# Layer-1 kernel-bank aggregation moved to split fp16 with a three-part attention operand, and the tail order of the layer-1 gate work on VectorE and TensorE

A Trainium2 kernel in raw Bass, reviewed for correctness before it was run.

## The reference

~~~python
import numpy as np
import jax
import jax.numpy as jnp
def _softmax(x, axis=-1):
    return jax.nn.softmax(x, axis=axis)
def _gelu(x):
    return jax.nn.gelu(x, approximate=True)
def _silu(x):
    return jax.nn.silu(x)
def _sigmoid(x):
    return jax.nn.sigmoid(x)
def _layernorm(x, axis=-1, eps=1e-05):
    m = jnp.mean(x, axis=axis, keepdims=True)
    v = jnp.var(x, axis=axis, keepdims=True)
    return (x - m) / jnp.sqrt(v + eps)
def _scatter_add(tgt, idx, src, axis=0):
    return tgt.at[idx].add(src)
def _segment_sum(src, seg, n):
    return jax.ops.segment_sum(src, seg, n)
kernel_name = 'mk_adaln_ffn_d2_seqx_r4_bd82c9'
def setup_inputs(seed: int=0):
    np.random.seed(seed)
    _w = jnp.asarray
    def _rec_inputs():
        import jax
        import jax.numpy as jnp
        _rk = jax.random.key(seed)
        x = -0.000125 + 0.9999 * jax.random.normal(jax.random.fold_in(_rk, 1), (64, 64, 1024), jnp.float32)
        _lenS = 64 - jax.random.randint(jax.random.fold_in(_rk, 7), (64,), 0, max(1, 64 // 4) + 1, jnp.int32)
        _lenS2 = 64 - jax.random.randint(jax.random.fold_in(_rk, 8), (64,), 0, max(1, 64 // 4) + 1, jnp.int32)
        cond_128 = 0.0061147 + 1.02565 * jax.random.normal(jax.random.fold_in(_rk, 11), (64, 128), jnp.float32)
        fside_S_0 = -0.022604 + 0.987366 * jax.random.normal(jax.random.fold_in(_rk, 12), (64,), jnp.float32)
        return (x, cond_128, fside_S_0)
    x, cond_128, fside_S_0 = _rec_inputs()
    def _L0_cond_setup():
        import jax, jax.numpy as jnp
        import numpy as np
        from jax import lax
        N, C_IN, L = (32, 64, 1024)
        C_OUT, K, GROUPS = (64, 9, 4)
        C_DIM, PAD, STRIDE = (128, 4, 1)
        key = jax.random.key(seed)
        k1, k2, k3, k4, k5 = jax.random.split(key, 5)
        x = jax.random.normal(k1, (N, C_IN, L), dtype=jnp.float32)
        c = jax.random.normal(k2, (N, C_DIM), dtype=jnp.float32)
        weight = jax.random.normal(k3, (C_OUT, C_IN // GROUPS, K), dtype=jnp.float32)
        c_weight = jax.random.normal(k4, (C_OUT, C_DIM), dtype=jnp.float32)
        bias = jax.random.normal(k5, (C_OUT,), dtype=jnp.float32)
        return {'x': x, 'c': c, 'weight': weight, 'c_weight': c_weight, 'bias': bias}
    _L0_cond_all = _L0_cond_setup()
    _L0_cond_in = {k: v for k, v in _L0_cond_all.items() if k in ('weight', 'c_weight')}
    del _L0_cond_all
    def _L0_ffn_setup():
        import jax, jax.numpy as jnp
        import numpy as np
        B, S, D, O, E, R = (2, 1024, 1024, 1024, 8, 16)
        TOP_K = 2
        SCALING = 32.0 / 16.0
        key = jax.random.key(seed)
        k = jax.random.split(key, 6)
        x = jax.random.normal(k[0], (B, S, D), dtype=jnp.float32)
        W_base = jax.random.normal(k[1], (O, D), dtype=jnp.float32) * 0.02
        b_base = jax.random.normal(k[2], (O,), dtype=jnp.float32) * 0.02
        W_router = jax.random.normal(k[3], (E, D), dtype=jnp.float32) * 0.01
        lora_A = jax.random.normal(k[4], (E, R, D), dtype=jnp.float32) * (1.0 / np.sqrt(D))
        lora_B = jax.random.normal(k[5], (E, O, R), dtype=jnp.float32) * 0.02
        return {'x': x, 'W_base': W_base, 'b_base': b_base, 'W_router': W_router, 'lora_A': lora_A, 'lora_B': lora_B}
    _L0_ffn_all = _L0_ffn_setup()
    _L0_ffn_in = {k: v for k, v in _L0_ffn_all.items() if k in ('W_base', 'b_base', 'W_router', 'lora_A', 'lora_B')}
    del _L0_ffn_all
    def _L1_cond_setup():
        import jax, jax.numpy as jnp
        import numpy as np
        K = 8
        T = 1.0
        D_EMBD = 128
        IN_C = 64
        OUT_C = 64
        BS = 32
        H = 1024
        HID = 128
        key = jax.random.key(seed)
        ks = jax.random.split(key, 10)
        s = lambda fan_in: 1.0 / np.sqrt(fan_in)
        return {'x': jax.random.normal(ks[0], (BS, IN_C, H), dtype=jnp.float32), 'embedding': jax.random.normal(ks[1], (BS, D_EMBD), dtype=jnp.float32), 'W0': jax.random.normal(ks[2], (D_EMBD, HID), dtype=jnp.float32) * s(D_EMBD), 'b0': jnp.zeros((HID,), dtype=jnp.float32), 'W1': jax.random.normal(ks[3], (HID, HID), dtype=jnp.float32) * s(HID), 'b1': jnp.zeros((HID,), dtype=jnp.float32), 'W2': jax.random.normal(ks[4], (HID, K), dtype=jnp.float32) * s(HID), 'b2': jnp.zeros((K,), dtype=jnp.float32), 'weight': jax.random.normal(ks[5], (K, OUT_C, IN_C, 1), dtype=jnp.float32) * s(IN_C), 'bias_k': jax.random.normal(ks[6], (K, OUT_C), dtype=jnp.float32) * 0.1}
    _L1_cond_all = _L1_cond_setup()
    _L1_cond_in = {k: v for k, v in _L1_cond_all.items() if k in ('W0', 'b0', 'W1', 'b1', 'W2', 'b2', 'weight', 'bias_k')}
    del _L1_cond_all
    def _L1_ffn_setup():
        import jax, jax.numpy as jnp
        import numpy as np
        B, S, D, O, E, R = (4, 512, 1024, 1024, 8, 16)
        SCALING = 32.0 / 16.0
        MAX_THRESHOLD = 0.125
        key = jax.random.key(seed)
        ks = jax.random.split(key, 8)
        return {'x': jax.random.normal(ks[0], (B, S, D), jnp.float32), 'W_base': jax.random.normal(ks[1], (O, D), jnp.float32) * (1.0 / np.sqrt(D)), 'b_base': jax.random.normal(ks[2], (O,), jnp.float32) * 0.02, 'W_gate': jax.random.normal(ks[3], (E, D), jnp.float32) * (1.0 / np.sqrt(D)), 'W_thr': jax.random.normal(ks[4], (D,), jnp.float32) * (1.0 / np.sqrt(D)), 'b_thr': jax.random.normal(ks[5], (1,), jnp.float32) * 0.02, 'A_w': jax.random.normal(ks[6], (E, R, D), jnp.float32) * (1.0 / np.sqrt(D)), 'B_w': jax.random.normal(ks[7], (E, O, R), jnp.float32) * (1.0 / np.sqrt(R))}
    _L1_ffn_all = _L1_ffn_setup()
    _L1_ffn_in = {k: v for k, v in _L1_ffn_all.items() if k in ('W_base', 'b_base', 'W_gate', 'W_thr', 'b_thr', 'A_w', 'B_w')}
    del _L1_ffn_all
    return {'x': x, 'cond_128': cond_128, 'fside_S_0': fside_S_0, 'L0_cond_weight': _L0_cond_in['weight'], 'L0_cond_c_weight': _L0_cond_in['c_weight'], 'L0_ffn_W_base': _L0_ffn_in['W_base'], 'L0_ffn_b_base': _L0_ffn_in['b_base'], 'L0_ffn_W_router': _L0_ffn_in['W_router'], 'L0_ffn_lora_A': _L0_ffn_in['lora_A'], 'L0_ffn_lora_B': _L0_ffn_in['lora_B'], 'L1_cond_W0': _L1_cond_in['W0'], 'L1_cond_b0': _L1_cond_in['b0'], 'L1_cond_W1': _L1_cond_in['W1'], 'L1_cond_b1': _L1_cond_in['b1'], 'L1_cond_W2': _L1_cond_in['W2'], 'L1_cond_b2': _L1_cond_in['b2'], 'L1_cond_weight': _L1_cond_in['weight'], 'L1_cond_bias_k': _L1_cond_in['bias_k'], 'L1_ffn_W_base': _L1_ffn_in['W_base'], 'L1_ffn_b_base': _L1_ffn_in['b_base'], 'L1_ffn_W_gate': _L1_ffn_in['W_gate'], 'L1_ffn_W_thr': _L1_ffn_in['W_thr'], 'L1_ffn_b_thr': _L1_ffn_in['b_thr'], 'L1_ffn_A_w': _L1_ffn_in['A_w'], 'L1_ffn_B_w': _L1_ffn_in['B_w']}
def reference(x, cond_128, fside_S_0, L0_cond_weight, L0_cond_c_weight, L0_ffn_W_base, L0_ffn_b_base, L0_ffn_W_router, L0_ffn_lora_A, L0_ffn_lora_B, L1_cond_W0, L1_cond_b0, L1_cond_W1, L1_cond_b1, L1_cond_W2, L1_cond_b2, L1_cond_weight, L1_cond_bias_k, L1_ffn_W_base, L1_ffn_b_base, L1_ffn_W_gate, L1_ffn_W_thr, L1_ffn_b_thr, L1_ffn_A_w, L1_ffn_B_w):
    import jax
    import jax.numpy as jnp
    def _L0_cond_ref(x, c, weight, c_weight, bias):
        import jax, jax.numpy as jnp
        import numpy as np
        from jax import lax
        N, C_IN, L = (32, 64, 1024)
        C_OUT, K, GROUPS = (64, 9, 4)
        C_DIM, PAD, STRIDE = (128, 4, 1)
        out = lax.conv_general_dilated(x, weight, window_strides=(STRIDE,), padding=[(PAD, PAD)], dimension_numbers=('NCH', 'OIH', 'NCH'), feature_group_count=GROUPS)
        ctx = jnp.einsum('nd,od->no', c, c_weight)
        out = out + ctx[:, :, None] + bias[None, :, None]
        return out
    def _L0_ffn_ref(x, W_base, b_base, W_router, lora_A, lora_B):
        import jax, jax.numpy as jnp
        import numpy as np
        B, S, D, O, E, R = (2, 1024, 1024, 1024, 8, 16)
        TOP_K = 2
        SCALING = 32.0 / 16.0
        d = x.shape[-1]
        n_experts = W_router.shape[0]
        xf = x.reshape(-1, d)
        logits = xf @ W_router.T
        probs = jax.nn.softmax(logits, axis=-1)
        topk_p, topk_i = jax.lax.top_k(probs, TOP_K)
        topk_p = topk_p / jnp.sum(topk_p, axis=-1, keepdims=True)
        w = jnp.sum(jax.nn.one_hot(topk_i, n_experts, dtype=xf.dtype) * topk_p[..., None], axis=1)
        h = jnp.einsum('td,erd->ter', xf, lora_A)
        lora_out = jnp.einsum('ter,eor,te->to', h, lora_B, w) * SCALING
        base = x @ W_base.T + b_base
        return base + lora_out.reshape(x.shape[:-1] + (W_base.shape[0],))
    def _L1_cond_ref(x, embedding, W0, b0, W1, b1, W2, b2, weight, bias_k):
        import jax, jax.numpy as jnp
        import numpy as np
        K = 8
        T = 1.0
        D_EMBD = 128
        IN_C = 64
        OUT_C = 64
        BS = 32
        H = 1024
        HID = 128
        h = jax.nn.gelu(embedding @ W0 + b0, approximate=False)
        h = jax.nn.gelu(h @ W1 + b1, approximate=False)
        att = jax.nn.softmax((h @ W2 + b2) / T, axis=-1)
        agg_w = jnp.einsum('bk,koi->boi', att, weight[..., 0])
        agg_b = att @ bias_k
        out = jnp.einsum('boi,bih->boh', agg_w, x) + agg_b[:, :, None]
        return out
    def _L1_ffn_ref(x, W_base, b_base, W_gate, W_thr, b_thr, A_w, B_w):
        import jax, jax.numpy as jnp
        import numpy as np
        B, S, D, O, E, R = (4, 512, 1024, 1024, 8, 16)
        SCALING = 32.0 / 16.0
        MAX_THRESHOLD = 0.125
        base = jnp.einsum('bsd,od->bso', x, W_base) + b_base
        xf = x.reshape(-1, D)
        gate = jax.nn.softmax(xf @ W_gate.T, axis=-1)
        thr = jax.nn.sigmoid(xf @ W_thr + b_thr[0]) * MAX_THRESHOLD
        adapted = gate - thr[:, None]
        selected = (adapted >= 0).astype(x.dtype)
        w = adapted * selected
        wsum = jnp.sum(w, axis=-1, keepdims=True)
        wsum = jnp.where(wsum == 0, jnp.ones_like(wsum), wsum)
        w = w / wsum
        h = jnp.einsum('nd,erd->ner', xf, A_w)
        moe = jnp.einsum('ner,ne,eor->no', h, w, B_w) * SCALING
        return base + moe.reshape(base.shape)
    x = x + _L0_ffn_ref(_L0_cond_ref(x, cond_128, L0_cond_weight, L0_cond_c_weight, fside_S_0), L0_ffn_W_base, L0_ffn_b_base, L0_ffn_W_router, L0_ffn_lora_A, L0_ffn_lora_B)
    x = x + _L1_ffn_ref(_L1_cond_ref(x, cond_128, L1_cond_W0, L1_cond_b0, L1_cond_W1, L1_cond_b1, L1_cond_W2, L1_cond_b2, L1_cond_weight, L1_cond_bias_k), L1_ffn_W_base, L1_ffn_b_base, L1_ffn_W_gate, L1_ffn_W_thr, L1_ffn_b_thr, L1_ffn_A_w, L1_ffn_B_w)
    return x
_drawn_inputs = setup_inputs
def setup_inputs(seed=0):
    import zlib
    import numpy as np
    out = dict(_drawn_inputs(seed))
    spreads = {'L1_cond_b0': (0.0, 0.1), 'L1_cond_b1': (0.0, 0.1), 'L1_cond_b2': (0.0, 0.1)}
    factors = {'L0_ffn_b_base': 23.095, 'L1_cond_bias_k': 6.517, 'L1_ffn_b_base': 39.454}
    for name, (base, spread) in spreads.items():
        noise = np.random.default_rng([zlib.crc32(name.encode()), seed]).standard_normal(out[name].shape)
        drawn = base * np.exp(spread * noise) if base else spread * noise
        out[name] = jnp.asarray(drawn.astype(out[name].dtype))
    for name, factor in factors.items():
        out[name] = (out[name] * factor).astype(out[name].dtype)
    return out
~~~

## The kernel before

This version passed the check below.

Parts that the change does not touch are left out, as marked.

~~~python
from contextlib import ExitStack
import concourse.bass as bass
from concourse import mybir
F32 = mybir.dt.float32
F16 = mybir.dt.float16
ALU = mybir.AluOpType
ACT = mybir.ActivationFunctionType
AX = mybir.AxisListType
P = 128
NB, CH, L = 64, 64, 1024
D = CH * 2
TILES = NB // 2
KT = L // P
PH = 8
NGRP, CG, TAPS = 4, 16, 9
NNG = 2 * NGRP
BLK = L // PH + 1
BLKP = BLK + 1
EXP, RANK = 8, 16
ER = EXP * RANK
CD, HID, NK = 128, 128, 8
HALF = L // 2
G0W, G1W = ER + EXP, ER + EXP + 1
WROW = 1168
STAGES = 4
S_CONV = 4.0
S_W = 1024.0
S_AGG = 64.0
S_HW = 2.0 / S_W
PSUM0 = 1.0 / (S_CONV * S_W)
PSUM1 = 1.0 / S_W
TINY = 1.1754944e-38
MAX_THR = 0.125
def wait(eng, sem, n):
    if isinstance(n, int) and n <= 0:
        return
    eng.wait_ge(sem, n)
class Step:
    def __init__(self, j, off, known=None):
        self.j, self.off, self.known = j, off, known
    def tile(self, d=0):
# ... lines 42 to 46 left out
    def there(self, d=0):
        return self.known is not None or 0 <= self.tile(d) < TILES
    def is_tile(self, n, d=0):
        return self.known is None and self.tile(d) == n
def pipeline(eng, body, loop_to, reach):
# ... lines 52 to 54 left out
    with eng.Fori(2, loop_to) as j:
        known = {n: j * 2 + n for n in range(reach[0], reach[1] + 1)}
        for count in known.values():
            eng.compute_val(count)
        for off in (0, 1):
            body(Step(j, off, known))
    for j in range(loop_to, TILES // 2 + 1):
        for off in (0, 1):
            body(Step(j, off))
def adaln_ffn(nc, x, cond_t, fside, conv_w, w_l0, lora_b0, b_l0, mlp_w, mlp_b2, kern_w, kern_b,
              w_l1, lora_b1, b_l1, b_thr, out):
    with ExitStack() as ctx:
        def sb(name, shape, dt=F32, stack=ctx):
            return stack.enter_context(nc.sbuf_tensor(name, shape, dt))
        def sem(name):
            return ctx.enter_context(nc.semaphore(name))
        w0 = sb("w0", [P, KT, 2, WROW], F16)
        bh = [sb(f"b{i}h", [P, L], F16) for i in range(2)]
        bl = [sb(f"b{i}l", [P, L], F16) for i in range(2)]
        toep_h = sb("toep_h", [P, 2 * PH, CH], F16)
        toep_l = sb("toep_l", [P, 2 * PH, CH], F16)
        ctxb = sb("ctxb", [P, NB * CH])
        aggb = sb("aggb", [P, NB * CH])
        agg_t = sb("agg_t", [P, TILES, CH])
        row16 = sb("row16", [P, 2, CH], F16)
        brow = [sb(f"brow{i}", [P, L]) for i in range(2)]
        ident = sb("ident", [P, P])
        sel = sb("sel", [P, NB], F16)
        tie = sb("tie", [P, EXP, EXP])
        bthr = sb("bthr", [P, 1])
# ... lines 85 to 98 left out
        aggh = sb("aggh", [P, D], F16)
        aggl = sb("aggl", [P, D], F16)
        stage = sb("stage", [P, STAGES - 1, WROW])
        lg = sb("lg", [P, EXP + 1])
# ... lines 103 to 110 left out
        winv = sb("winv", [P, 2])
        thr = sb("thr", [P, 1])
        hw = sb("hw", [P, ER])
        hwh = sb("hwh", [P, D], F16)
        hwl = sb("hwl", [P, D], F16)
        with ExitStack() as pre:
            kw = sb("kw", [NK, CH, CH], F32, pre)
            kb = sb("kb", [NK, CH], F32, pre)
            cond = sb("cond", [CD, NB + CH], F32, pre)
            embt, cwt = cond[:, 0:NB], cond[:, NB:NB + CH]
            fsb = sb("fsb", [NB, CH], F32, pre)
            row32 = sb("row32", [NB, 2, CH], F32, pre)
            mlp = sb("mlp", [HID, 2 * HID + NK + 2], F32, pre)
            mw0, mw1, mw2 = mlp[:, 0:HID], mlp[:, HID:2 * HID], mlp[:, 2 * HID:2 * HID + NK]
            mb0, mb1 = (mlp[:, c:c + 1] for c in (2 * HID + NK, 2 * HID + NK + 1))
            mb2 = sb("mb2", [NB, NK], F32, pre)
            h1 = sb("h1", [HID, NB], F32, pre)
            h2 = sb("h2", [HID, NB], F32, pre)
            alg = sb("alg", [NB, NK], F32, pre)
            anm = sb("anm", [NB, 1], F32, pre)
            aex = sb("aex", [NB, NK], F32, pre)
            asum = sb("asum", [NB, 1], F32, pre)
            ainv = sb("ainv", [NB, 1], F32, pre)
            att = sb("att", [NB, NK], F32, pre)
            attt = sb("attt", [NK, NB], F32, pre)
        w1 = sb("w1", [P, KT, 2, WROW], F16)
        toep = x1[:, 0, :].rearrange("p (c o) -> p c o", o=CH)
        acc = [ctx.enter_context(nc.psum_tensor(f"acc{i}", [P, L], F32)) for i in range(2)]
        mix = ctx.enter_context(nc.psum_tensor("mix", [P, L], F32))
        gat = ctx.enter_context(nc.psum_tensor("gat", [P, HALF], F32))
        hwt = ctx.enter_context(nc.psum_tensor("hwt", [P, HALF], F32))
        s_zero = sem("s_zero")
        s_const = sem("s_const")
        s_toep = sem("s_toep")
        s_cond = sem("s_cond")
        s_mlp = sem("s_mlp")
        s_kern = sem("s_kern")
        s_rows = sem("s_rows")
        s_nthr = sem("s_nthr")
        s_toep_h = sem("s_toep_h")
        s_toep_l = sem("s_toep_l")
        s_row_mm = sem("s_row_mm")
        s_row = sem("s_row")
        s_bcast = sem("s_bcast")
        s_bcast_out = sem("s_bcast_out")
        s_mlp_mm = sem("s_mlp_mm")
        s_mlp_act = sem("s_mlp_act")
        s_mlp_dve = sem("s_mlp_dve")
        s_agg = sem("s_agg")
        s_agg_out = sem("s_agg_out")
# ... lines 161 to 193 left out
        s_out = [sem(f"s_out{i}") for i in range(2)]
        def weights(src, dst, width):
            return [(src[:, k, :], dst[:, k, 0, 0:width], dst[:, k, 1, 0:width], width) for k in range(KT)]
        lora = [(b, bh[i][:, :], bl[i][:, :], L) for i, b in enumerate((lora_b0, lora_b1))]
# ... lines 198 to 200 left out
        CLEAR = LAYER0 + 4
        slots = [n % STAGES if n < LAYER0 else (n + 1) % (STAGES - 1) for n in range(len(pieces))]
        LAST_IN_XB = max(n for n in range(len(pieces)) if slots[n] == STAGES - 1)
# ... lines 204 to 234 left out
        def _(sp):
            def load_x(slot, n):
                sp.dma_start(x_in[:, slot, :], rows(x, n)).then_inc(s_x[slot], 16)
            sp.dma_start(cond[:, :], cond_t).then_inc(s_cond, 16)
            load_x(0, 0)
            sp.dma_start(x1[:, 0, :], bass.AP(conv_w.tensor, conv_w.offset, [
                [conv_w.shape[1] * CH, CG], [CH, PH], [1, 2 * PH * CH]])).then_inc(s_toep, 16)
            sp.dma_start(fsb[:, :], fside.partition_broadcast(NB)).then_inc(s_cond, 16)
            def body(s):
                if s.there(-2):
                    wait(sp, s_o, s.tile(-1))
# ... lines 246 to 251 left out
                if s.known:
                    wait(sp, s_xb, s.tile(2))
                if s.there(2):
                    wait(sp, s_xh, s.tile(3))
                    wait(sp, s_xl, s.tile(3))
                    wait(sp, s_conv, s.tile(1))
# ... lines 258 to 268 left out
                if s.there(-2):
                    sp.dma_start(rows(out, s.tile(-2)), stage[:, s.slot(), 0:L]).then_inc(s_out[s.slot()], 16)
                if s.there(3) and not s.is_tile(1, 3):
                    if not s.known:
                        wait(sp, s_xb, s.tile(2))
                    load_x(s.slot(3), s.tile(3))
# ... lines 275 to 278 left out
            for p in range(2):
                sp.wait_ge(s_out[p], 16 * TILES // 2)
        @block.gpsimd
        def _(pool):
            for dst, src in ((mlp, mlp_w), (mb2, mlp_b2.partition_broadcast(NB))):
                pool.dma_start(dst[:, :], src).then_inc(s_mlp, 16)
            put_stage(pool, 0)
            nc.gpsimd.memset(sel[:, :], 0.0).then_inc(s_const, 1)
            nc.gpsimd.memset(ident[:, :], 0.0).then_inc(s_const, 1)
            pool.wait_ge(s_const, 2)
            for h in range(2):
                nc.gpsimd.affine_select(out=sel[:, :], in_=sel[:, :], compare_op=ALU.not_equal, fill=1.0,
                                        base=-h * NB, pattern=[[-1, NB]], channel_multiplier=1)\
                    .then_inc(s_const, 1)
                pool.wait_ge(s_const, 3 + h)
            nc.gpsimd.affine_select(out=ident[:, :], in_=ident[:, :], compare_op=ALU.not_equal, fill=1.0,
                                    base=0, pattern=[[-1, P]], channel_multiplier=1).then_inc(s_const, 1)
            for dst, src in ((kb[:, :], kern_b), (kw[:, :, :], kern_w)):
                pool.dma_start(dst, src).then_inc(s_kern, 16)
            for n in range(1, STAGES):
                if n == 2:
                    pool.wait_ge(s_xp[0], 16 * NNG)
                put_stage(pool, n)
            for dst, src in ((bthr, b_thr), (brow[0], b_l0), (brow[1], b_l1)):
                if dst is brow[0]:
                    pool.wait_ge(s_split_h, 4)
                pool.dma_start(dst[:, :], src.partition_broadcast(P)).then_inc(s_rows, 16)
            nc.gpsimd.memset(tie[:, :, :], 0.0).then_inc(s_const, 1)
            nc.gpsimd.memset(aggh[:, :], 0.0).then_inc(s_const, 1)
            nc.gpsimd.memset(aggl[:, :], 0.0).then_inc(s_const, 1)
            pool.wait_ge(s_const, 6)
            nc.gpsimd.affine_select(out=tie[:, :, :], in_=tie[:, :, :], compare_op=ALU.is_ge, fill=-TINY,
                                    base=0, pattern=[[-1, EXP], [1, EXP]], channel_multiplier=0)\
                .then_inc(s_const, 1)
            def body(s):
                if s.there(0):
                    wait(pool, s_x1, s.tile(1))
                    wait(pool, s_x1h, s.tile(1))
                    wait(pool, s_x1l, s.tile(1))
                    if s.is_tile(0):
                        pool.wait_ge(s_rows, 16 * 3)
                    nc.gpsimd.tensor_tensor(x1[:, s.slot(), :], x1[:, s.slot(), :], brow[1][:, :], ALU.add)\
                        .then_inc(s_x1b, 1)
                if s.there(2):
                    wait(pool, s_x[s.slot()], (s.pair(2) + 1) * 16)
                    wait(pool, s_x1, s.tile(1))
                    if s.is_tile(0, 2):
                        pool.wait_ge(s_rows, 16 * 3)
                        pool.wait_ge(s_split_h, LAST_IN_XB + 1)
                        pool.wait_ge(s_split_l, LAST_IN_XB + 1)
                    nc.gpsimd.tensor_tensor(xb[:, s.slot(), :], x_in[:, s.slot(), :], brow[0][:, :], ALU.add)\
                        .then_inc(s_xb, 1)
            pipeline(pool, body, TILES // 2 - 1, (1, 4))
        @block.scalar
        def _(act):
            def split_high(n):
                if n == CLEAR:
                    act.wait_ge(s_agg, 2)
                landed(act, n)
                nc.scalar.activation(pieces[n][1], staged(n), ACT.Copy, scale=S_W).then_inc(s_split_h, 1)
            def rows_out(n):
                act.wait_ge(s_bcast, n + 1)
                k = n // 2
                nc.scalar.activation((ctxb, aggb)[n % 2][:, k * L:(k + 1) * L], acc[1][:, :], ACT.Copy)\
                    .then_inc(s_bcast_out, 1)
            def agg_out(r):
                act.wait_ge(s_agg, r + 1)
                for q in range(2):
                    for e in range(2):
                        src = acc[1][q * CH:(q + 1) * CH, :].rearrange("p (o b) -> p b o", b=NB)
                        a = nc.scalar.activation(agg_t[e * CH:(e + 1) * CH, :, 32 * r + q:32 * r + 32:2],
                                                 src[:, e:NB:2, :], ACT.Copy)
                a.then_inc(s_agg_out, 1)
            def split_x(s):
                wait(act, s_x[s.slot()], (s.pair(2) + 1) * 16)
                if s.there(0):
                    wait(act, s_xp[s.slot()], (s.pair() + 1) * 16 * NNG)
                for src, f0, f1, b0 in by_phase(s.slot()):
                    a = nc.scalar.activation(xs[:, s.slot(), f0:f1, 0, b0:b0 + BLK - 1], src, ACT.Copy)
                a.then_inc(s_xh, 1)
            def prelude():
                act.wait_ge(s_mlp, 16 * 2)
                act.wait_ge(s_mlp_mm, 1)
                nc.scalar.activation(h1[:, :], hwt[:, 0:NB], ACT.Gelu, bias=mb0[:, 0:1]).then_inc(s_mlp_act, 1)
                act.wait_ge(s_toep, 16)
                nc.scalar.activation(toep_h[:, :, :], toep[:, :, :], ACT.Copy, scale=S_CONV).then_inc(s_toep_h, 1)
                act.wait_ge(s_mlp_mm, 2)
                nc.scalar.activation(h2[:, :], gat[:, 0:NB], ACT.Gelu, bias=mb1[:, 0:1]).then_inc(s_mlp_act, 1)
                rows_out(0)
                split_high(0)
                split_high(1)
                act.wait_ge(s_mlp_dve, 2)
                nc.scalar.activation(aex[:, :], alg[:, :], ACT.Exp, bias=anm[:, 0:1], accum_out=asum[:, 0:1])\
                    .then_inc(s_mlp_act, 1)
                split_high(2)
            def body(s):
                def z_high():
                    wait(act, s_z32, s.tile(0))
                    nc.scalar.activation(zh[:, :, :], act32[:, :, :], ACT.Copy).then_inc(s_zh, 1)
                if s.there(-1) and not s.is_tile(1):
                    z_high()
                if s.there(0):
                    wait(act, s_lg[0], s.tile(1))
                    nc.scalar.activation(ex[:, :], lg[:, 0:EXP], ACT.Exp, bias=nmax[:, 0:1])\
                        .then_inc(s_ex[0], 1)
                if spreads(s):
                    rows_out(2 * s.tile())
# ... lines 386 to 395 left out
                if s.there(0):
                    wait(act, s_ht[0], s.tile(1))
                    nc.scalar.activation(hwh[:, :], hwt[:, 0:D], ACT.Copy, scale=S_HW).then_inc(s_hth[0], 1)
                if s.is_tile(1):
                    split_high(LAYER0 + 8)
                    split_x(s)
                if spreads(s):
                    rows_out(2 * s.tile() + 1)
                if s.there(1):
                    wait(act, s_y32, s.tile(2))
                    nc.scalar.activation(yh[:, :, :], act32[:, :, :], ACT.Copy).then_inc(s_yh, 1)
                if s.is_tile(0):
                    agg_out(1)
# ... lines 409 to 418 left out
                if s.there(0):
# ... lines 420 to 422 left out
                    else:
                        wait(act, s_z, s.tile(0))
                    for h in range(2):
                        a = nc.scalar.activation(aggh[h * CH:(h + 1) * CH, h * CH:(h + 1) * CH],
                                                 agg_of(h, s.tile()), ACT.Copy, scale=S_AGG)
                    a.then_inc(s_aggh, 1)
                    wait(act, s_x1, s.tile(1))
                    nc.scalar.activation(x1h[:, :], x1[:, s.slot(), :], ACT.Copy).then_inc(s_x1h, 1)
                if s.is_tile(0):
                    for n in range(LAYER0 + 3, LAYER0 + 6):
                        split_high(n)
                if s.there(-1):
                    wait(act, s_lg[1], s.tile(0))
# ... lines 436 to 439 left out
                    wait(act, s_ht[1], s.tile(0))
                    nc.scalar.activation(hwh[:, :], hwt[:, 0:D], ACT.Copy, scale=S_HW).then_inc(s_hth[1], 1)
            pipeline(act, body, TILES // 2 - 1, (-1, 4))
        @block.vector
        def _(dve):
            def low(dst, full, high, scale, done):
                return nc.vector.scalar_tensor_tensor(out=dst, in0=full, scalar=scale, in1=high,
                                                      op0=ALU.mult, op1=ALU.subtract).then_inc(done, 1)
            def split_low(n):
                dve.wait_ge(s_split_h, n + 1)
                low(pieces[n][2], staged(n), pieces[n][1], S_W, s_split_l)
            def split_rows(n):
                dve.wait_ge(s_row_mm, n + 1)
                src = (gat[0:NB, 128:128 + CH], hwt[0:NB, 128:128 + CH])[n]
                scale = (S_CONV, 1.0)[n]
                if n == 0:
                    dve.wait_ge(s_cond, 16 * 2)
                    nc.vector.tensor_tensor(row32[:, n, :], src, fsb[:, :], ALU.add)\
                        .then_inc(s_row, 1)
                else:
                    nc.vector.tensor_copy(row32[:, n, :], src).then_inc(s_row, 1)
                dve.wait_ge(s_row, 3 * n + 1)
                nc.vector.tensor_scalar(row16[0:NB, n, :], row32[:, n, :], scale, None, ALU.mult)\
                    .then_inc(s_row, 1)
                dve.wait_ge(s_row, 3 * n + 2)
                low(row16[NB:P, n, :], row32[:, n, :], row16[0:NB, n, :], scale, s_row)
            def prelude():
                dve.wait_ge(s_toep_h, 1)
                low(toep_l[:, :, :], toep[:, :, :], toep_h[:, :, :], S_CONV, s_toep_l)
                dve.wait_ge(s_mlp_mm, 3)
                nc.vector.tensor_tensor(alg[:, :], hwt[0:NB, 256:256 + NK], mb2[:, :], ALU.add)\
                    .then_inc(s_mlp_dve, 1)
                dve.wait_ge(s_mlp_dve, 1)
                nc.vector.tensor_reduce(anm[:, :], alg[:, :], AX.X, ALU.max, negate=True).then_inc(s_mlp_dve, 1)
                split_low(0)
                split_low(1)
                dve.wait_ge(s_mlp_act, 3)
                nc.vector.reciprocal(ainv[:, :], asum[:, :]).then_inc(s_mlp_dve, 1)
                dve.wait_ge(s_mlp_dve, 3)
                nc.vector.tensor_scalar(att[:, :], aex[:, :], ainv[:, 0:1], None, ALU.mult).then_inc(s_mlp_dve, 1)
            def split_x(s):
                wait(dve, s_xh, s.tile(3))
                for src, f0, f1, b0 in by_phase(s.slot()):
                    a = nc.vector.tensor_tensor(xs[:, s.slot(), f0:f1, 1, b0:b0 + BLK - 1], src,
                                                xs[:, s.slot(), f0:f1, 0, b0:b0 + BLK - 1], ALU.subtract)
                a.then_inc(s_xl, 1)
            def y_add(s):
                wait(dve, s_conv, s.tile(2))
                nc.vector.tensor_tensor(
                    y_out, conv_out,
                    row_of(ctxb, s.tile(1)).rearrange("p (g o) -> p g o", g=NNG).unsqueeze(2)
                    .broadcast_to([P, NNG, PH, CG]), ALU.add).then_inc(s_y32, 1)
            DEPTH0, DEPTH1 = 6, 9
            def gate0(s):
                t0 = s.tile() * (DEPTH0 + DEPTH1) - DEPTH1
                if s.is_tile(0):
                    t0 = 0
                wait(dve, s_g[0], s.tile(1))
# ... lines 498 to 502 left out
                wait(dve, s_ex[0], s.tile(1))
# ... lines 504 to 520 left out
            def weigh(i):
                nc.vector.scalar_tensor_tensor(
                    out=hw[:, :].rearrange("p (e r) -> p e r", e=EXP),
                    in0=gat[:, 0:ER].rearrange("p (e r) -> p e r", e=EXP), scalar=winv[:, 0:1],
                    in1=wsel[:, :].unsqueeze(2).broadcast_to([P, EXP, RANK]),
                    op0=ALU.mult, op1=ALU.mult).then_inc(s_hw[i], 1)
            def gate1(s):
                t0 = s.tile() * (DEPTH0 + DEPTH1) + DEPTH0 - DEPTH1
                if not s.there(0):
                    t0 = TILES * DEPTH0 + s.tile(-1) * DEPTH1
                wait(dve, s_g[1], s.tile(0))
# ... lines 532 to 536 left out
                wait(dve, s_ex[1], s.tile(0) * 2)
                nc.vector.tensor_scalar(wsum[:, 1:2], wsum[:, 1:2], 1.0, None, ALU.add).then_inc(s_dve, 1)
                dve.wait_ge(s_dve, t0 + 2)
                nc.vector.reciprocal(winv[:, :], wsum[:, :]).then_inc(s_dve, 1)
                dve.wait_ge(s_dve, t0 + 3)
                nc.vector.tensor_scalar(thr[:, :], winv[:, 1:2], MAX_THR, None, ALU.mult).then_inc(s_dve, 1)
                dve.wait_ge(s_dve, t0 + 4)
                nc.vector.tensor_scalar(rank[:, :], ex[:, :], winv[:, 0:1], thr[:, 0:1], ALU.mult,
                                        ALU.subtract).then_inc(s_dve, 1)
                dve.wait_ge(s_dve, t0 + 5)
                nc.vector.tensor_scalar(wsel[:, :], rank[:, :], 0.0, None, ALU.max).then_inc(s_dve, 1)
                dve.wait_ge(s_dve, t0 + 6)
                nc.vector.tensor_reduce(wden[:, :], wsel[:, :], AX.X, ALU.add).then_inc(s_dve, 1)
# ... lines 550 to 556 left out
            def body(s):
                def z_add(d=0):
                    wait(dve, s_z, s.tile(d))
                    if s.there(0) and not d:
                        wait(dve, s_yl, s.tile(1))
                    nc.vector.scalar_tensor_tensor(
                        out=act32[:, :, :], in0=mix[:, :].rearrange("p (j n) -> p j n", n=D),
                        scalar=1.0 / S_AGG,
                        in1=row_of(aggb, s.tile(d - 1)).unsqueeze(1).broadcast_to([P, KT, D]),
                        op0=ALU.mult, op1=ALU.add).then_inc(s_z32, 1)
                if s.there(-1) and not s.is_tile(1) and not s.is_tile(TILES):
                    z_add()
                if s.there(-2):
                    wait(dve, s_acc[1], s.tile(-1))
                    wait(dve, s_x1b, s.tile(-1))
                    if s.is_tile(2) or s.is_tile(3):
                        dve.wait_ge(s_split_l, 2 * LAYER0)
                    if s.there(-4):
                        wait(dve, s_out[s.slot()], s.pair(-2) * 16)
                    nc.vector.scalar_tensor_tensor(out=stage[:, s.slot(), 0:L], in0=acc[1][:, :], scalar=PSUM1,
                                                   in1=x1[:, s.slot(), :], op0=ALU.mult, op1=ALU.add)\
                        .then_inc(s_o, 1)
                if s.there(0):
                    gate0(s)
                if s.is_tile(0):
                    split_low(LAYER0 + 2)
                if s.is_tile(1):
                    z_add()
                if s.there(-1):
                    wait(dve, s_zh, s.tile(0))
                    nc.vector.tensor_tensor(zl[:, :, :], act32[:, :, :], zh[:, :, :], ALU.subtract)\
                        .then_inc(s_zl, 1)
                if s.is_tile(1):
                    for n in range(LAYER0 + 6, LAYER0 + 8):
                        split_low(n)
                if s.there(2) and not s.is_tile(1, 2) and not s.is_tile(3, 2):
                    split_x(s)
                if s.is_tile(-2):
# ... lines 595 to 599 left out
                if s.there(0):
                    wait(dve, s_hth[0], s.tile(1))
                    low(hwl[:, :], hwt[:, 0:D], hwh[:, :], S_HW, s_htl[0])
                if s.is_tile(1):
                    split_low(LAYER0 + 8)
                    split_x(s)
                if s.there(1):
                    if s.is_tile(-1):
                        dve.wait_ge(s_bcast_out, 1)
                    if not s.is_tile(0):
                        wait(dve, s_zl, s.tile(0))
                        y_add(s)
                    if s.is_tile(-1):
                        dve.wait_ge(s_mlp_mm, 4)
                        nc.vector.tensor_copy(attt[:, :], gat[0:NK, 256:256 + NB]).then_inc(s_mlp_dve, 1)
                        split_rows(1)
                    wait(dve, s_yh, s.tile(2))
                    nc.vector.tensor_tensor(yl[:, :, :], act32[:, :, :], yh[:, :, :], ALU.subtract)\
                        .then_inc(s_yl, 1)
                if s.is_tile(-1):
                    for n in range(2, 6):
                        split_low(n)
                    split_x(s)
                    for n in range(6, LAYER0 + 2):
                        split_low(n)
                        if n == LAYER0 - 1:
                            dve.wait_ge(s_rows, 16 * 3)
                            nc.vector.tensor_scalar(nthr[:, :], bthr[:, :], -1.0, None, ALU.mult)\
                                .then_inc(s_nthr, 1)
                if s.there(0):
                    wait(dve, s_acc[0], s.tile(1))
                    wait(dve, s_xb, s.tile(1))
                    wait(dve, s_o, s.tile(-1))
# ... lines 633 to 637 left out
                    wait(dve, s_aggh, s.tile(1))
                    for h in range(2):
                        a = nc.vector.scalar_tensor_tensor(
                            out=aggl[h * CH:(h + 1) * CH, h * CH:(h + 1) * CH], in0=agg_of(h, s.tile()),
# ... lines 642 to 644 left out
                    wait(dve, s_x1h, s.tile(1))
# ... lines 646 to 650 left out
                if s.there(-1):
                    gate1(s)
                    if s.is_tile(TILES - 1):
                        wait(dve, s_zl, s.tile(0))
                        z_add(1)
                    wait(dve, s_hth[1], s.tile(0))
# ... lines 657 to 666 left out
        def _(pe):
            def gates(i, ah, al, width, k):
                for n, (a, w) in enumerate(((ah, 0), (ah, 1), (al, 0))):
                    m = nc.tensor.matmul(gat[:, 0:width], a[:, k, :], (w0, w1)[i][:, k, w, :][:, L:L + width],
# ... lines 671 to 684 left out
            def turn_hw(s, i):
                wait(pe, s_hw[i], s.tile(1 - i))
                nc.tensor.transpose(hwt[:, 0:D], hw[:, :], ident[:, :]).then_inc(s_ht[i], 1)
            def conv(s):
                for g in range(NNG):
# ... lines 690 to 703 left out
            def spread(n):
                if n >= 1:
                    pe.wait_ge(s_bcast_out, n)
                if n == 1:
                    pe.wait_ge(s_row, 6)
                if n == 2:
                    pe.wait_ge(s_agg_out, 2)
# ... lines 711 to 718 left out
            def next_conv(s):
                wait(pe, s_xp[s.slot(1)], (s.pair(1) + 1) * 16 * NNG)
                wait(pe, s_z32, s.tile(0))
                conv(s)
            def mix_channels(s, d=0):
                wait(pe, s_x1h, s.tile(1 + d))
                wait(pe, s_x1l, s.tile(1 + d))
                wait(pe, s_aggl, s.tile(1 + d))
                if s.there(1):
                    wait(pe, s_y32, s.tile(2 + d))
                mixing()
            def prelude():
                pe.wait_ge(s_cond, 16 * 2)
                nc.tensor.matmul(gat[0:NB, 128:128 + CH], embt[:, :], cwt[:, :], start=True, stop=True)\
                    .then_inc(s_row_mm, 1)
                pe.wait_ge(s_mlp, 16 * 2)
                nc.tensor.matmul(hwt[:, 0:NB], mw0[:, :], embt[:, :], start=True, stop=True).then_inc(s_mlp_mm, 1)
                pe.wait_ge(s_row, 3)
                pe.wait_ge(s_const, 5)
                pe.wait_ge(s_mlp_act, 1)
                nc.tensor.matmul(gat[:, 0:NB], mw1[:, :], h1[:, :], start=True, stop=True).then_inc(s_mlp_mm, 1)
                spread(0)
                pe.wait_ge(s_mlp_act, 2)
                nc.tensor.matmul(hwt[0:NB, 256:256 + NK], h2[:, :], mw2[:, :], start=True, stop=True)\
                    .then_inc(s_mlp_mm, 1)
            def bias_rows():
                pe.wait_ge(s_mlp_dve, 4)
                nc.tensor.transpose(gat[0:NK, 256:256 + NB], att[:, :], ident[0:NB, 0:NB]).then_inc(s_mlp_mm, 1)
                pe.wait_ge(s_mlp_dve, 5)
                pe.wait_ge(s_kern, 16 * 2)
                nc.tensor.matmul(hwt[0:NB, 128:128 + CH], attt[:, :], kb[:, :], start=True, stop=True)\
                    .then_inc(s_row_mm, 1)
            def aggregate(r):
                if r == 0:
                    pe.wait_ge(s_bcast_out, 2)
                else:
                    pe.wait_ge(s_agg_out, r)
                for o in range(16):
                    c = 32 * r + 2 * o
                    m = nc.tensor.matmul(acc[1][:, o * NB:(o + 1) * NB],
                                         kw[:, c:c + 2, :].rearrange("k a i -> k (a i)"), attt[:, :],
                                         start=True, stop=True)
                m.then_inc(s_agg, 1)
            def body(s):
                if s.is_tile(-1):
                    prelude()
                if s.there(0):
                    wait(pe, s_yh, s.tile(1))
                    wait(pe, s_yl, s.tile(1))
                    if s.is_tile(0):
                        for k in range(KT):
                            pe.wait_ge(s_split_h, k + 1)
                            pe.wait_ge(s_split_l, k + 1)
                            m = gates(0, yh, yl, G0W, k)
                            if k < 4:
                                base(0, yh, yl, k)
                            if k == 1:
                                spread(1)
                            if k == 2:
                                aggregate(0)
                        m.then_inc(s_g[0], 1)
                        for k in range(4, KT):
                            if k == 6:
# ... lines 782 to 784 left out
                    else:
                        for k in range(KT):
                            m = gates(0, yh, yl, G0W, k)
                        m.then_inc(s_g[0], 1)
                        if spreads(s):
                            spread(2 * s.tile())
# ... lines 791 to 800 left out
                    if s.is_tile(0):
                        aggregate(1)
                if s.there(1) and not s.is_tile(0):
                    if s.is_tile(0, 1):
                        pe.wait_ge(s_toep_l, 1)
# ... lines 806 to 808 left out
                if spreads(s):
                    spread(2 * s.tile() + 1)
                if s.there(0):
                    wait(pe, s_hth[0], s.tile(1))
                    wait(pe, s_htl[0], s.tile(1))
                    lora_b(0)
                if s.there(-1):
                    wait(pe, s_zh, s.tile(0))
                    wait(pe, s_zl, s.tile(0))
                    if s.is_tile(0, -1):
                        pe.wait_ge(s_split_l, 2 * LAYER0)
                    wait(pe, s_o, s.tile(-1))
                    if spreads(s):
                        pe.wait_ge(s_bcast_out, 2 * s.tile() + 2)
                    for k in range(KT):
                        m = gates(1, zh, zl, G1W, k)
                    m.then_inc(s_g[1], 1)
                    for k in range(KT):
                        if k == KT - 2 and s.is_tile(TILES - 1):
                            mix_channels(s)
                        if k == KT - 1 and not s.there(0):
                            turn_hw(s, 1)
                        base(1, zh, zl, k)
                    if s.there(0):
                        turn_hw(s, 1)
                if s.there(0) and not s.is_tile(0) and not s.is_tile(TILES - 1):
                    mix_channels(s)
                if s.there(-1):
                    wait(pe, s_hth[1], s.tile(0))
                    wait(pe, s_htl[1], s.tile(0))
                    lora_b(1)
            pipeline(pe, body, TILES // 2 - 1, (-1, 3))
def kernel(**inputs):
    import numpy as _np
    import concourse.bacc as _bacc
    from concourse import mybir as _mybir
    from concourse.bass_utils import run_bass_kernel_spmd as _run
    a = {k: _np.asarray(v) for k, v in inputs.items()}
    w0 = _np.concatenate([a["L0_ffn_W_base"], a["L0_ffn_lora_A"].reshape(ER, L), a["L0_ffn_W_router"]])
    w1 = _np.concatenate([a["L1_ffn_W_base"], a["L1_ffn_A_w"].reshape(ER, L), a["L1_ffn_W_gate"],
                          a["L1_ffn_W_thr"].reshape(1, L)])
    args = [
        ("x", a["x"].reshape(NB * CH, L)),
        ("cond_t", _np.concatenate([a["cond_128"].T, a["L0_cond_c_weight"].T], axis=1)),
        ("fside", a["fside_S_0"]),
        ("conv_w", _np.pad(a["L0_cond_weight"].transpose(1, 2, 0), ((0, 0), (PH - 1, PH - 1), (0, 0)))),
        ("w_l0", w0.reshape(L + G0W, P, PH)[:, :, ::-1].transpose(1, 2, 0)),
        ("lora_b0", a["L0_ffn_lora_B"].transpose(0, 2, 1).reshape(ER, L)),
        ("b_l0", a["L0_ffn_b_base"]),
        ("mlp_w", _np.concatenate([a["L1_cond_W0"], a["L1_cond_W1"], a["L1_cond_W2"],
                                   a["L1_cond_b0"][:, None], a["L1_cond_b1"][:, None]], axis=1)),
        ("mlp_b2", a["L1_cond_b2"]),
        ("kern_w", a["L1_cond_weight"].reshape(NK, CH, CH)),
        ("kern_b", a["L1_cond_bias_k"]),
        ("w_l1", w1.reshape(L + G1W, KT, P).transpose(2, 1, 0)),
        ("lora_b1", a["L1_ffn_B_w"].transpose(0, 2, 1).reshape(ER, L)),
        ("b_l1", a["L1_ffn_b_base"]),
        ("b_thr", a["L1_ffn_b_thr"]),
    ]
    nc = _bacc.Bacc("TRN2", target_bir_lowering=False, num_devices=1)
    arrays, aps = {}, {}
    for name, v in args:
        v = _np.ascontiguousarray(v)
        arrays[f"{name}_dram"] = v
        aps[name] = nc.dram_tensor(f"{name}_dram", v.shape, _mybir.dt.from_np(v.dtype), kind="ExternalInput").ap()
    aps["out"] = nc.dram_tensor("out_dram", (NB * CH, L), _mybir.dt.float32, kind="ExternalOutput").ap()
    adaln_ffn(nc, **aps)
    r = _run(nc, [arrays], core_ids=[0])
    return r.results[0]["out_dram"].reshape(NB, CH, L)
~~~

## The change

The aggregation of the eight layer-1 kernels and their biases ran as fp32 matmuls. It now runs in fp16: weights and bias arrive as one 128-partition tile and are split into high and low halves. SBUF-to-SBUF DMAs then stack those halves as `h, l, h` over 24 partitions, and the attention is stacked to match as `ah, ah, al`, so one K=24 matmul sums the three cross terms, with `PSUM_K` removing the scales. Separately, the last tile computes its low half before the previous output is staged, and TensorE issues the layer-1 gate matmuls before it waits for `acc[1]`.

~~~diff
--- before.py
+++ after.py
@@ -18,18 +18,21 @@
 BLKP = BLK + 1
 EXP, RANK = 8, 16
 ER = EXP * RANK
 CD, HID, NK = 128, 128, 8
+KROW = CH * CH + CH
 HALF = L // 2
 G0W, G1W = ER + EXP, ER + EXP + 1
 WROW = 1168
 STAGES = 4
 S_CONV = 4.0
 S_W = 1024.0
 S_AGG = 64.0
+S_ATT = 1024.0
 S_HW = 2.0 / S_W
 PSUM0 = 1.0 / (S_CONV * S_W)
 PSUM1 = 1.0 / S_W
+PSUM_K = 1.0 / (S_ATT * S_W)
 TINY = 1.1754944e-38
 MAX_THR = 0.125
 def wait(eng, sem, n):
     if isinstance(n, int) and n <= 0:
@@ -60,9 +63,9 @@
             body(Step(j, off, known))
     for j in range(loop_to, TILES // 2 + 1):
         for off in (0, 1):
             body(Step(j, off))
-def adaln_ffn(nc, x, cond_t, fside, conv_w, w_l0, lora_b0, b_l0, mlp_w, mlp_b2, kern_w, kern_b,
+def adaln_ffn(nc, x, cond_t, fside, conv_w, w_l0, lora_b0, b_l0, mlp_w, mlp_b2, kern,
               w_l1, lora_b1, b_l1, b_thr, out):
     with ExitStack() as ctx:
         def sb(name, shape, dt=F32, stack=ctx):
             return stack.enter_context(nc.sbuf_tensor(name, shape, dt))
@@ -113,10 +116,12 @@
         hw = sb("hw", [P, ER])
         hwh = sb("hwh", [P, D], F16)
         hwl = sb("hwl", [P, D], F16)
         with ExitStack() as pre:
-            kw = sb("kw", [NK, CH, CH], F32, pre)
-            kb = sb("kb", [NK, CH], F32, pre)
+            kern32 = sb("kern32", [P, KROW // 16], F32, pre)
+            kern_h = sb("kern_h", [P, KROW // 16], F16, pre)
+            kern_l = sb("kern_l", [P, KROW // 16], F16, pre)
+            kern3 = sb("kern3", [3 * NK, KROW], F16, pre)
             cond = sb("cond", [CD, NB + CH], F32, pre)
             embt, cwt = cond[:, 0:NB], cond[:, NB:NB + CH]
             fsb = sb("fsb", [NB, CH], F32, pre)
             row32 = sb("row32", [NB, 2, CH], F32, pre)
@@ -130,10 +135,11 @@
             anm = sb("anm", [NB, 1], F32, pre)
             aex = sb("aex", [NB, NK], F32, pre)
             asum = sb("asum", [NB, 1], F32, pre)
             ainv = sb("ainv", [NB, 1], F32, pre)
-            att = sb("att", [NB, NK], F32, pre)
-            attt = sb("attt", [NK, NB], F32, pre)
+            att = sb("att", [NB, 3, NK], F32, pre)
+            atth = sb("atth", [NB, NK], F16, pre)
+            attt = sb("attt", [3 * NK, NB], F16, pre)
         w1 = sb("w1", [P, KT, 2, WROW], F16)
         toep = x1[:, 0, :].rearrange("p (c o) -> p c o", o=CH)
         acc = [ctx.enter_context(nc.psum_tensor(f"acc{i}", [P, L], F32)) for i in range(2)]
         mix = ctx.enter_context(nc.psum_tensor("mix", [P, L], F32))
@@ -144,8 +150,10 @@
         s_toep = sem("s_toep")
         s_cond = sem("s_cond")
         s_mlp = sem("s_mlp")
         s_kern = sem("s_kern")
+        s_kern_split = sem("s_kern_split")
+        s_kern3 = sem("s_kern3")
         s_rows = sem("s_rows")
         s_nthr = sem("s_nthr")
         s_toep_h = sem("s_toep_h")
         s_toep_l = sem("s_toep_l")
@@ -292,12 +300,15 @@
                     .then_inc(s_const, 1)
                 pool.wait_ge(s_const, 3 + h)
             nc.gpsimd.affine_select(out=ident[:, :], in_=ident[:, :], compare_op=ALU.not_equal, fill=1.0,
                                     base=0, pattern=[[-1, P]], channel_multiplier=1).then_inc(s_const, 1)
-            for dst, src in ((kb[:, :], kern_b), (kw[:, :, :], kern_w)):
-                pool.dma_start(dst, src).then_inc(s_kern, 16)
+            pool.dma_start(kern32[:, :], kern).then_inc(s_kern, 16)
             for n in range(1, STAGES):
                 if n == 2:
+                    pool.wait_ge(s_kern_split, 2)
+                    for part, src in enumerate((kern_h, kern_l, kern_h)):
+                        pool.dma_start(kern3[part * NK:(part + 1) * NK, :].rearrange("k (a b) -> k a b", a=16),
+                                       src[:, :]).then_inc(s_kern3, 16)
                     pool.wait_ge(s_xp[0], 16 * NNG)
                 put_stage(pool, n)
             for dst, src in ((bthr, b_thr), (brow[0], b_l0), (brow[1], b_l1)):
                 if dst is brow[0]:
@@ -346,9 +357,9 @@
                 for q in range(2):
                     for e in range(2):
                         src = acc[1][q * CH:(q + 1) * CH, :].rearrange("p (o b) -> p b o", b=NB)
                         a = nc.scalar.activation(agg_t[e * CH:(e + 1) * CH, :, 32 * r + q:32 * r + 32:2],
-                                                 src[:, e:NB:2, :], ACT.Copy)
+                                                 src[:, e:NB:2, :], ACT.Copy, scale=PSUM_K)
                 a.then_inc(s_agg_out, 1)
             def split_x(s):
                 wait(act, s_x[s.slot()], (s.pair(2) + 1) * 16)
                 if s.there(0):
@@ -456,15 +467,19 @@
                     dve.wait_ge(s_cond, 16 * 2)
                     nc.vector.tensor_tensor(row32[:, n, :], src, fsb[:, :], ALU.add)\
                         .then_inc(s_row, 1)
                 else:
-                    nc.vector.tensor_copy(row32[:, n, :], src).then_inc(s_row, 1)
+                    nc.vector.tensor_scalar(row32[:, n, :], src, PSUM_K, None, ALU.mult).then_inc(s_row, 1)
                 dve.wait_ge(s_row, 3 * n + 1)
                 nc.vector.tensor_scalar(row16[0:NB, n, :], row32[:, n, :], scale, None, ALU.mult)\
                     .then_inc(s_row, 1)
                 dve.wait_ge(s_row, 3 * n + 2)
                 low(row16[NB:P, n, :], row32[:, n, :], row16[0:NB, n, :], scale, s_row)
             def prelude():
+                dve.wait_ge(s_kern, 16)
+                nc.vector.tensor_scalar(kern_h[:, :], kern32[:, :], S_W, None, ALU.mult).then_inc(s_kern_split, 1)
+                dve.wait_ge(s_kern_split, 1)
+                low(kern_l[:, :], kern32[:, :], kern_h[:, :], S_W, s_kern_split)
                 dve.wait_ge(s_toep_h, 1)
                 low(toep_l[:, :, :], toep[:, :, :], toep_h[:, :, :], S_CONV, s_toep_l)
                 dve.wait_ge(s_mlp_mm, 3)
                 nc.vector.tensor_tensor(alg[:, :], hwt[0:NB, 256:256 + NK], mb2[:, :], ALU.add)\
@@ -475,9 +490,15 @@
                 split_low(1)
                 dve.wait_ge(s_mlp_act, 3)
                 nc.vector.reciprocal(ainv[:, :], asum[:, :]).then_inc(s_mlp_dve, 1)
                 dve.wait_ge(s_mlp_dve, 3)
-                nc.vector.tensor_scalar(att[:, :], aex[:, :], ainv[:, 0:1], None, ALU.mult).then_inc(s_mlp_dve, 1)
+                nc.vector.tensor_scalar(att[:, 0:2, :], aex[:, :].unsqueeze(1).broadcast_to([NB, 2, NK]),
+                                        ainv[:, 0:1], S_ATT, ALU.mult, ALU.mult).then_inc(s_mlp_dve, 1)
+                dve.wait_ge(s_mlp_dve, 4)
+                nc.vector.tensor_copy(atth[:, :], att[:, 0, :]).then_inc(s_mlp_dve, 1)
+                dve.wait_ge(s_mlp_dve, 5)
+                nc.vector.tensor_tensor(att[:, 2, :], att[:, 0, :], atth[:, :], ALU.subtract)\
+                    .then_inc(s_mlp_dve, 1)
             def split_x(s):
                 wait(dve, s_xh, s.tile(3))
                 for src, f0, f1, b0 in by_phase(s.slot()):
                     a = nc.vector.tensor_tensor(xs[:, s.slot(), f0:f1, 1, b0:b0 + BLK - 1], src,
@@ -563,10 +584,16 @@
                         out=act32[:, :, :], in0=mix[:, :].rearrange("p (j n) -> p j n", n=D),
                         scalar=1.0 / S_AGG,
                         in1=row_of(aggb, s.tile(d - 1)).unsqueeze(1).broadcast_to([P, KT, D]),
                         op0=ALU.mult, op1=ALU.add).then_inc(s_z32, 1)
+                def z_low():
+                    wait(dve, s_zh, s.tile(0))
+                    nc.vector.tensor_tensor(zl[:, :, :], act32[:, :, :], zh[:, :, :], ALU.subtract)\
+                        .then_inc(s_zl, 1)
                 if s.there(-1) and not s.is_tile(1) and not s.is_tile(TILES):
                     z_add()
+                if s.is_tile(TILES):
+                    z_low()
                 if s.there(-2):
                     wait(dve, s_acc[1], s.tile(-1))
                     wait(dve, s_x1b, s.tile(-1))
                     if s.is_tile(2) or s.is_tile(3):
@@ -581,12 +608,10 @@
                 if s.is_tile(0):
                     split_low(LAYER0 + 2)
                 if s.is_tile(1):
                     z_add()
-                if s.there(-1):
-                    wait(dve, s_zh, s.tile(0))
-                    nc.vector.tensor_tensor(zl[:, :, :], act32[:, :, :], zh[:, :, :], ALU.subtract)\
-                        .then_inc(s_zl, 1)
+                if s.there(-1) and not s.is_tile(TILES):
+                    z_low()
                 if s.is_tile(1):
                     for n in range(LAYER0 + 6, LAYER0 + 8):
                         split_low(n)
                 if s.there(2) and not s.is_tile(1, 2) and not s.is_tile(3, 2):
@@ -610,9 +635,9 @@
                         wait(dve, s_zl, s.tile(0))
                         y_add(s)
                     if s.is_tile(-1):
                         dve.wait_ge(s_mlp_mm, 4)
-                        nc.vector.tensor_copy(attt[:, :], gat[0:NK, 256:256 + NB]).then_inc(s_mlp_dve, 1)
+                        nc.vector.tensor_copy(attt[:, :], gat[0:3 * NK, 256:256 + NB]).then_inc(s_mlp_dve, 1)
                         split_rows(1)
                     wait(dve, s_yh, s.tile(2))
                     nc.vector.tensor_tensor(yl[:, :, :], act32[:, :, :], yh[:, :, :], ALU.subtract)\
                         .then_inc(s_yl, 1)
@@ -741,13 +766,14 @@
                 pe.wait_ge(s_mlp_act, 2)
                 nc.tensor.matmul(hwt[0:NB, 256:256 + NK], h2[:, :], mw2[:, :], start=True, stop=True)\
                     .then_inc(s_mlp_mm, 1)
             def bias_rows():
-                pe.wait_ge(s_mlp_dve, 4)
-                nc.tensor.transpose(gat[0:NK, 256:256 + NB], att[:, :], ident[0:NB, 0:NB]).then_inc(s_mlp_mm, 1)
-                pe.wait_ge(s_mlp_dve, 5)
-                pe.wait_ge(s_kern, 16 * 2)
-                nc.tensor.matmul(hwt[0:NB, 128:128 + CH], attt[:, :], kb[:, :], start=True, stop=True)\
+                pe.wait_ge(s_mlp_dve, 6)
+                nc.tensor.transpose(gat[0:3 * NK, 256:256 + NB], att[:, :, :].rearrange("b s k -> b (s k)"),
+                                    ident[0:NB, 0:NB]).then_inc(s_mlp_mm, 1)
+                pe.wait_ge(s_mlp_dve, 7)
+                pe.wait_ge(s_kern3, 16 * 3)
+                nc.tensor.matmul(hwt[0:NB, 128:128 + CH], attt[:, :], kern3[:, CH * CH:], start=True, stop=True)\
                     .then_inc(s_row_mm, 1)
             def aggregate(r):
                 if r == 0:
                     pe.wait_ge(s_bcast_out, 2)
@@ -755,9 +781,9 @@
                     pe.wait_ge(s_agg_out, r)
                 for o in range(16):
                     c = 32 * r + 2 * o
                     m = nc.tensor.matmul(acc[1][:, o * NB:(o + 1) * NB],
-                                         kw[:, c:c + 2, :].rearrange("k a i -> k (a i)"), attt[:, :],
+                                         kern3[:, c * CH:(c + 2) * CH], attt[:, :],
                                          start=True, stop=True)
                 m.then_inc(s_agg, 1)
             def body(s):
                 if s.is_tile(-1):
@@ -816,14 +842,14 @@
                     wait(pe, s_zh, s.tile(0))
                     wait(pe, s_zl, s.tile(0))
                     if s.is_tile(0, -1):
                         pe.wait_ge(s_split_l, 2 * LAYER0)
+                    for k in range(KT):
+                        m = gates(1, zh, zl, G1W, k)
+                    m.then_inc(s_g[1], 1)
                     wait(pe, s_o, s.tile(-1))
                     if spreads(s):
                         pe.wait_ge(s_bcast_out, 2 * s.tile() + 2)
-                    for k in range(KT):
-                        m = gates(1, zh, zl, G1W, k)
-                    m.then_inc(s_g[1], 1)
                     for k in range(KT):
                         if k == KT - 2 and s.is_tile(TILES - 1):
                             mix_channels(s)
                         if k == KT - 1 and not s.there(0):
@@ -857,10 +883,10 @@
         ("b_l0", a["L0_ffn_b_base"]),
         ("mlp_w", _np.concatenate([a["L1_cond_W0"], a["L1_cond_W1"], a["L1_cond_W2"],
                                    a["L1_cond_b0"][:, None], a["L1_cond_b1"][:, None]], axis=1)),
         ("mlp_b2", a["L1_cond_b2"]),
-        ("kern_w", a["L1_cond_weight"].reshape(NK, CH, CH)),
-        ("kern_b", a["L1_cond_bias_k"]),
+        ("kern", _np.concatenate([a["L1_cond_weight"].reshape(NK, CH * CH), a["L1_cond_bias_k"]], axis=1)
+         .reshape(P, KROW // 16)),
         ("w_l1", w1.reshape(L + G1W, KT, P).transpose(2, 1, 0)),
         ("lora_b1", a["L1_ffn_B_w"].transpose(0, 2, 1).reshape(ER, L)),
         ("b_l1", a["L1_ffn_b_base"]),
         ("b_thr", a["L1_ffn_b_thr"]),
~~~

## The check

The check is the build for the chip, then a run in the instruction-level simulator with its race detector on. The run must end, and the outputs must be finite and agree with the reference within bounds. The ways it can end:

A. it passes
B. a data race: two accesses to the same memory (SBUF, PSUM or DRAM) that nothing orders, a PSUM bank conflict among them
C. a semaphore race: a wait that different increments can meet, or an increment or clear that is not ordered with a wait and can change what the wait sees
D. deadlock or hang: instructions wait on each other for ever, whether the build finds the cycle, the simulator stops, or the run times out
E. NaN or inf turns up in an output or on the way
F. wrong values: finite, but they differ from the reference by more than the check allows
G. a read of memory that was never written or still holds another tile's data, or an access out of bounds
H. the build refuses the kernel: no space, an operand or instruction that the hardware rules do not allow, or a check of the builder such as low-precision accumulation
I. the chip stops the program with an error

## The review, before the run

**Memory shared with `w1` (highest risk).** The `pre` tensors are freed before `w1` is allocated, so the two overlap.
- The old `pre` set took about 19.9 KB per partition. The new one takes 1040 + 520 + 520 + 8320 for the kernel tensors and about 3.2 KB for the rest, so about 13.6 KB.
- One `w1` k-slice is 2·1168·2 = 4672 B, so the overlap shrinks from slices 0–4 to slices 0–2.
- The piece order is not shown. Pieces split before `CLEAR` could not legally touch the old `kw` or `attt`, which leaves slices 5–7 and the second LoRA, exactly four pieces. They stay clear.
- Later pieces wait `act.wait_ge(s_agg, 2)`. That follows the last aggregate on TensorE, which follows `pe.wait_ge(s_kern3, 16 * 3)` and `pe.wait_ge(s_mlp_dve, 7)`. Those cover the DMA reads of `kern_h` and `kern_l`, the VectorE reads of `kern32`, and all uses of `att`, `atth` and `attt`.

**`kern32` → `kern_h`/`kern_l` → `kern3`.** VectorE waits for `s_kern` 16, increments `s_kern_split`, waits for 1, then increments to 2. The pool waits for 2 before its three DMAs. `s_kern3` reaches 48 and is waited for in full.

**Deadlock at the pool's new wait.** `kern32` is issued before `put_stage(1)`. By the visible dependencies, VectorE's earlier work needs x, `cond`, `fsb` and TensorE's first matmul, not stages 2 or 3. Stages 0 and 1, which VectorE needs next, are already issued.

**`s_mlp_dve` count.** Add 1, max 2, reciprocal 3, `att` 4, `atth` 5, low part 6, `attt` 7. The transpose waits for 6 and the bias matmul for 7. ScalarE's wait for 2 is unaffected.

**Layout.** `kern` is (8, 4160) reshaped to (128, 260), so partition 16k+a holds chunk a of row k. The destination `"k (a b) -> k a b"` walks the same order, with partitions only in dim 0. This avoids the hazard on the Trainium skill's DMA page ("DMA: Bandwidth & Descriptors"), where a later SBUF dim that steps partitions mis-addresses. Unequal shapes already occur in the `conv_w` load, [128,1024] against [16,8,1024]. This one is on the pool queue, which is a small doubt.

**Operands.** Columns `c*CH:(c+2)*CH` match the old `(a i)` order, and the bias is the last 64 columns. The transpose writes all of `gat[0:24, 256:320]`, still in the first quadrant. All 24 rows of `kern3` and all three parts of `att` are written before use.

**Numerics.** Rows give h·ah + l·ah + h·al. Only l·al is lost, about 2^-22 relative. Weights times 1024 reach hundreds, biases a few thousand, attention at most 1024, all inside fp16. `PSUM_K` = 2^-20 is applied in both `agg_out` and `split_rows(1)`.

**Early `z_low` at step 64 (least trusted).** It now precedes the `s_acc[1]` wait that used to stand before it.
- At step 63 `mix_channels` runs at k = 6, so `s_z` 64 does not cover the reads of `zl` by `base` at k = 6 and 7.
- VectorE ends step 63 with `wait(dve, s_hth[1], s.tile(0))`. That follows ScalarE's wait for `s_ht[1]` 63, whose transpose is issued after the whole `base` loop. TensorE completes matmuls in order, so the write is safe.
- ScalarE's `z_high` opens step 64 and needs only `s_z32` 64, which VectorE gave at step 63. There is no cycle.
- `is_tile(TILES)` is false inside `Fori`, so `z_low` runs once per tile.

**Gates moved ahead of `s_o`.** The gates write `gat`; `s_o` and `s_bcast_out` guard `acc[1]`, which `base` touches and the gates do not. For steps up to 63, `gat`'s layer-0 readers finish before `s_htl[0]`, which TensorE waits for first. At step 64 the last reader is `weigh(1)` of step 63, before `s_htl[1]` 63. `s_o` reaches 63 at step 64, as waited.

Chances: A 89, B 3, C 1, D 2, E 0.5, F 1.5, G 0.5, H 2, I 0.5.

Forecast: A.

## The result

The version passed the check.

## Why

The check passed. No run with a part of the change left out is shown, so the orderings below are read from the code. The result agrees with them but does not isolate any one of them.

**The kernel tile and its halves.** VectorE waits for `s_kern` 16, writes `kern_h`, waits for 1, then writes `kern_l`. The pool holds its three copies behind `pool.wait_ge(s_kern_split, 2)`. With 1 there, the copy of `kern_l` could have read bytes that VectorE was still writing. TensorE waits for the whole sum, `pe.wait_ge(s_kern3, 16 * 3)`. Three DMAs share that semaphore, so a smaller value would not say which of them had landed.

**No cycle at the new pool wait.** In code order `pool.dma_start(kern32[:, :], kern)` stands before the stage loop, and stage 1 is issued before the wait at `n == 2`. VectorE's part needs only that load and whatever precedes its prelude. The call to the prelude is in lines left out.

**Layout.** `kern` has 8 rows of 4160 values, cut into 128 rows of 260, so partition 16k+a holds chunk a of row k. The view `"k (a b) -> k a b"` walks the destination in the same order, and only dim 0 steps partitions.

**Pairing and scale.** The rows stack `(kern_h, kern_l, kern_h)`. The attention holds the scaled value in parts 0 and 1, and its remainder in part 2. The copy into fp16 `attt` rounds parts 0 and 1 as `atth` was rounded, so `ah` and `al` match.
- The sum is h·ah + l·ah + h·al.
- Attention stacked as ah, al, ah would have given 2·h·ah + l·al, about twice the value.
- `PSUM_K` is 2^-20 and stands in both readers, `agg_out` and `split_rows(1)`.

**Semaphore count.** `s_mlp_dve` goes 1 to 6 in the VectorE prelude and 7 at the copy into `attt`. The waits are 6 before the transpose and 7 before the bias matmul. The old value 5 at the second place would have let the matmul read `attt` before it was written.

**Memory under `w1`.** The freed `pre` tensors take about 13.6 KB per partition, against 19.9 KB before. If both start at the same address, the new range lies inside the 16384 bytes of the old `kw`, which TensorE read up to the last aggregate. A piece that could safely be split before `CLEAR` then still can. Later pieces wait for `s_agg` 2, which follows every read of the new tensors through TensorE.

**Early `z_low`.** Count steps as 2j+off, as `known` does. `TILES = NB // 2` is 32, so at step 32 (j = 16, off = 0) VectorE writes `zl` before the `s_acc[1]` wait.
- The earlier readers are the gate and `base` matmuls of step 31, k = 6 and 7 included.
- VectorE's `wait(dve, s_hth[1], s.tile(0))` of step 31 covers them. It follows ScalarE's wait on `s_ht[1]`, whose transpose stands after the `base` loop.
- The guard `not s.is_tile(TILES)` keeps the second call out. Without it `zl` could be written again while TensorE, already past `s_zl` 32, reads it.

**Gates before `s_o`.** `s_o` and `s_bcast_out` protect `acc[1]`, and both still stand before the `base` loop. The gates write `gat`. The layer-0 read in `weigh` is ordered by `s_hw[0]`, on which `turn_hw` waits. Moving the waits below `base` would have let TensorE overwrite `acc[1]` while VectorE stages it.

**Not settled.** The order of the pieces, the call sites of the VectorE prelude and of `bias_rows`, and the lines that read the logits are left out.

## On a chip

No run on a chip is shown, so how the three SBUF-to-SBUF copies with unequal shapes behave there is not run. That they address correctly rests on the code and on the DMA rule, cited in the review, that partitions come from dim 0 alone. Nothing shown tells whether either half of the change saves time.

## The review in hindsight

The review forecast A and was right. The deciding step was at the place it trusted least: it saw that the last count of `s_z` does not cover the reads of `zl` by `base` at k = 6 and 7. It then found the edge that does, through `s_hth[1]` and the transpose after the loop.

Its numbers there are wrong. `TILES = NB // 2` is 32, so the steps and counts it writes as 63 and 64 are 31 and 32; the orderings it names hold with the right numbers.

Three other points could be tighter. The argument over `w1` counts "exactly four pieces" although the piece order is left out. The plainer point is that the new range fits inside the old `kw`, given the same start address.

For `gat` at step 32 it cites `s_htl[1]`. The nearer edge is `s_hw[1]`, on which TensorE waits in `turn_hw` directly after `weigh(1)` has read `gat`.

Under numerics it gives the three products without checking that `atth` and the fp16 copy into `attt` round the same fp32 value. They do, and the split depends on it.

## What to carry to other kernels

When a write is moved ahead of a wait, list every reader of the old contents and find another edge that covers the last of them, not just most of them. When a wait is moved, name every buffer it guards and check that it still stands before the first access that needs it. When several DMAs in flight together share one semaphore, wait for the full sum: the Trainium skill's page "DMA: Bandwidth & Descriptors" says an intermediate value does not tell which bytes have landed. When operands are split into high and low parts and stacked, write out the products row by row and check that each scale is removed at every reader.
